# A change to a kernel

A Trainium2 kernel in raw Bass. Each change is traced through the code before it is run; then its result is given, and at the end why.

## The inputs

The reference program's inputs, by name, type and shape:

~~~text
x: float32 [3125, 256]
src: int32 [50000]
dst: int32 [50000]
edge_attr_64: float32 [50000, 64]
edge_weight: float32 [50000]
L0_gnn_W: float32 [256, 256]
L0_gnn_att_src: float32 [8, 32]
L0_gnn_att_dst: float32 [8, 32]
L0_gnn_bias: float32 [256]
L0_gnn_ln_w: float32 [256]
L0_gnn_ln_b: float32 [256]
L0_ffn_router_w: float32 [8, 256]
L0_ffn_w1: float32 [8, 256, 256]
L0_ffn_b1: float32 [8, 256]
L0_ffn_w2: float32 [8, 256, 256]
L0_ffn_b2: float32 [8, 256]
L1_gnn_W1: float32 [256, 576]
L1_gnn_b1: float32 [256]
L1_gnn_W2: float32 [256, 256]
L1_gnn_b2: float32 [256]
L1_gnn_W_ih: float32 [768, 256]
L1_gnn_b_ih: float32 [768]
L1_gnn_W_hh: float32 [768, 256]
L1_gnn_b_hh: float32 [768]
L1_ffn_router_w: float32 [32, 256]
L1_ffn_router_b: float32 [32]
L1_ffn_W1: float32 [32, 256, 64]
L1_ffn_b1: float32 [32, 64]
L1_ffn_W2: float32 [32, 64, 256]
L1_ffn_b2: float32 [32, 256]
L2_gnn_weight: float32 [256, 256]
L2_gnn_bias: float32 [256]
L2_ffn_Wr: float32 [256, 8]
L2_ffn_br: float32 [8]
L2_ffn_W1: float32 [8, 256, 256]
L2_ffn_b1: float32 [8, 256]
L2_ffn_g1: float32 [8, 256]
L2_ffn_be1: float32 [8, 256]
L2_ffn_m1: float32 [8, 256]
L2_ffn_v1: float32 [8, 256]
L2_ffn_W2: float32 [8, 256, 256]
L2_ffn_b2: float32 [8, 256]
L2_ffn_g2: float32 [8, 256]
L2_ffn_be2: float32 [8, 256]
L2_ffn_m2: float32 [8, 256]
L2_ffn_v2: float32 [8, 256]
L2_ffn_Wo: float32 [8, 256, 256]
L2_ffn_bo: float32 [8, 256]
L3_gnn_c1_w1: float32 [256, 256]
L3_gnn_c1_b1: float32 [256]
L3_gnn_c1_w2: float32 [256, 256]
L3_gnn_c1_b2: float32 [256]
L3_gnn_c1_g: float32 [256]
L3_gnn_c1_b: float32 [256]
L3_gnn_bn1_g: float32 [256]
L3_gnn_bn1_b: float32 [256]
L3_gnn_c2_w1: float32 [256, 256]
L3_gnn_c2_b1: float32 [256]
L3_gnn_c2_w2: float32 [256, 256]
L3_gnn_c2_b2: float32 [256]
L3_gnn_c2_g: float32 [256]
L3_gnn_c2_b: float32 [256]
L3_gnn_bn2_g: float32 [256]
L3_gnn_bn2_b: float32 [256]
L3_ffn_gate_w: float32 [256, 16]
L3_ffn_gate_b: float32 [16]
L3_ffn_w1: float32 [16, 256, 512]
L3_ffn_b1: float32 [16, 512]
L3_ffn_w2: float32 [16, 512, 256]
L3_ffn_b2: float32 [16, 256]
L3_ffn_gamma: float32 [256]
L3_ffn_beta: float32 [256]
~~~

## The kernel

This version passes the check below. Parts that the changes do not touch are left out, as marked.

~~~python
# ... lines 1 to 3 stand in the diff
F32 = mybir.dt.float32
I32 = mybir.dt.int32
BF16 = mybir.dt.bfloat16
ALU = mybir.AluOpType
ACT = mybir.ActivationFunctionType
AX = mybir.AxisListType.X
N, D, E = 3125, 256, 50000
P = 125
NB = N // P
K = D // 128
EC = E // P
NT = (E + NB * 127) // 128 + 1
NT += -NT % 32
SLOTS = NT * 128
G = 8
GROUPS = NT // G
U = 4
HEADS, HC = 8, 32
ED = 64
CH = 4
# ... lines 24 to 27 left out
XG = D + 8
def chunk_blocks(c):
    return range(CH * c, min(CH * c + CH, NB))
class Chain:
    def __init__(self, eng, sem, base=0):
        self.eng, self.sem, self.base, self.n = eng, sem, base, 0
        self.meanwhile = None
    def step(self, ins):
        ins.then_inc(self.sem, 1)
        self.n += 1
    def sync(self):
        self.eng.wait_ge(self.sem, self.base + self.n)
    def link(self, ins):
        self.step(ins)
        if self.meanwhile:
            self.meanwhile()
        self.sync()
    def loop(self, i, per):
        body = Chain(self.eng, self.sem, self.base + self.n + i * per)
# ... lines 47 to 59 left out
def phase(nc, name):
    with nc.cleanup_on_exit(), ExitStack() as ctx:
        def sb(what, shape, dt=F32):
            return ctx.enter_context(nc.sbuf_tensor(f"{name}_{what}", shape, dt))
        def sem(what):
            return nc.alloc_semaphore(f"{name}_{what}")
        yield sb, sem
def bc(ap, n):
    return ap.unsqueeze(2).to_broadcast([ap.shape[0], ap.shape[1], n])
def bc_mid(ap, n):
    return ap.unsqueeze(1).to_broadcast([ap.shape[0], n, ap.shape[1]])
def row(ap, n=P):
# ... lines 72 to 80 left out
def place_vectors():
    place, tile, at = {}, 0, 0
    for name, e, f in VECTORS:
        rows = e * f // 128
        if at + rows > 128:
            tile, at = tile + 1, 0
# ... lines 87 to 89 left out
TURNED = [("L1_gnn_W1", 256, 576), ("L0_ffn_router_w", 8, 256)]
# ... lines 91 to 100 left out
AG = 4
AR = 6
ER = 3
def turning(nc, S, A, sb, names):
    natural = {n: sb(n, [128, -(-r // 128), c]) for n, r, c in names}
    turned = {n: sb(n + "_t", [128, -(-c // 128), r]) for n, r, c in names}
    loads, jobs, stores = [], [], []
    for n, r, c in names:
# ... lines 109 to 112 left out
        for a in range(-(-r // 128)):
            for b in range(-(-c // 128)):
                rows, cols = min(128, r - a * 128), min(128, c - b * 128)
# ... lines 116 to 124 left out
class Ranking:
    def __init__(self, S, sb, sem, name, bank, addr, blk):
        self.name, self.bank, self.addr, self.blk = name, bank, addr, blk
        self.key = sb(f"{name}_key", [P, EC])
        self.counted, self.based, self.step = sem(f"{name}_counted"), sem(f"{name}_based"), sem(f"{name}_step")
        self.ge = S.acc[:].rearrange("p t c -> p (t c)").bitcast(BF16)[:, 0:(NB + 1) * EC]\
            .rearrange("p (b e) -> p b e", e=EC)
        self.onehot = S.xn[:].rearrange("p t c -> p (t c)").bitcast(BF16)[:, 0:NB * EC]\
# ... lines 133 to 142 left out
    def dve(self, dve, S, T, meanwhile=None):
        ch = Chain(dve, self.step)
        ge, onehot = self.ge, self.onehot
# ... lines 146 to 195 left out
        self.ch = ch
    def blocks(self, dve, S, T):
        ch = self.ch
# ... lines 199 to 204 left out
    RING = 3
    def __init__(self, S, A, sb, sem):
        self.S, self.A = S, A
        self.addr, self.blk = sb("edge_slot", [P, SC], I32), S.local["src"]
        self.stage, self.pad = sb("edge_stage", [P, self.RING, SG, EW]), sb("edge_pad", [P, EW])
        self.loaded = [sem(f"edge_rows_in{r}") for r in range(self.RING)]
        self.scattered = [sem(f"edge_rows_out{r}") for r in range(self.RING)]
        self.pads_out, self.go = sem("edge_pads_out"), sem("edge_go")
        self.groups, self.columns = 0, 0
# ... lines 214 to 249 left out
def front(nc, S, A, scatter, gat):
    place, ntiles = place_vectors()
    S.column = {name: tile * 128 + at for name, (tile, at, _) in place.items()}
    AGROUPS = EC // AG
    a_src, node, most = gat.a_src, gat.node, gat.most
    with phase(nc, "front") as (sb, sem):
        vec = sb("vec", [128, ntiles, 128])
        turned, loads, jobs, stores = turning(nc, S, A, sb, TURNED)
        vec_zero, consts, pads_set = sem("vec_zero"), sem("consts"), sem("pads_set")
        keys_in, loaded, blocks_turned, blocks_copied, stored = (
            sem(x) for x in ("keys_in", "loaded", "blocks_turned", "blocks_copied", "stored"))
# ... lines 261 to 267 left out
        T = Tables()
        T.one_t, T.ones_p, T.before = sb("one_t", [128, EC]), sb("ones_p", [P, 128]), sb("before", [P, P])
        T.iota_t, T.pad_no = sb("iota_t", [128, NT]), sb("pad_no", [P, PADC])
        T.count, T.total, T.free = sb("count", [P, NB]), sb("total", [128, NB]), sb("free", [128, NB])
        T.tiles_i, T.tiles = sb("tiles_i", [128, NB], I32), sb("tiles", [128, NB])
# ... lines 273 to 276 left out
        src = Ranking(S, sb, sem, "src", 6, scatter.addr, scatter.blk)
# ... lines 278 to 282 left out
        stage = back[0:P, 0:EC, :]
# ... lines 284 to 297 left out
        NW = 5
        work = sb("work", [P, NW, D])
# ... lines 300 to 511 left out
def layer_norm(nc, S, name, turn=True):
# ... lines 513 to 515 left out
        dve_step, var_ready, root_ready = sem("dve_step"), sem("var_ready"), sem("root_ready")
        normed, turned, emptied = sem("blocks_normed"), sem("blocks_turned"), sem("banks_emptied")
# ... lines 518 to 550 left out
def inverse_root(ch, dve, S, src, eps, var, root, inv, var_ready, root_ready, n=1):
# ... lines 552 to 559 left out
class Group:
    def __init__(self, n, slot, turn, least):
        self.n, self.slot, self.turn, self.least = n, slot, turn, least
    def tiles(self):
        return bass.ds(self.n * G, G)
    def next(self):
        return Group(self.n + 1, (self.slot + 1) % U, self.turn + (self.slot + 1) // U, self.least + 1)
    def previous(self):
        return Group(self.n - 1, (self.slot - 1) % U, self.turn + (self.slot - 1) // U, self.least - 1)
    def since(self, back):
        assert isinstance(self.n, int) or self.least >= back
        return self.least >= back
    def tile_since(self, t, back):
        assert isinstance(self.n, int) or self.least * G + t >= back
        return self.least * G + t >= back
def pipeline(eng, *stages, groups=GROUPS):
    def step(i, g):
        for lag, stage in stages:
            n = U * i + (g - lag)
            if not isinstance(i, int):
                stage(Group(n, (g - lag) % U, i + (g - lag) // U, 2 * U + g - lag))
            elif 0 <= n < groups:
                stage(Group(n, n % U, n // U, n))
# ... lines 583 to 590 left out
def gather_groups(pool, ends, table, rows, free, gathered, go, after=None):
# ... lines 592 to 602 left out
def rows_in(q):
    return (q.turn + 1) * 16 * G
def one_hots(dve, S, q, onehot, local, selected):
    dve.tensor_tensor(onehot[:, q.slot % onehot.shape[1]], bc_mid(S.iota[:, 0:P], G), bc(local[:, q.tiles()], P),
                      ALU.is_equal).then_inc(selected, 1)
def even_turn(q):
    return (q.n // 2 + 1) * 16 if isinstance(q.n, int) else (q.turn * (U // 2) + q.slot // 2 + 1) * 16
def accumulate(dve, S, q, ids, width, banks, summed, added, tiles=range(G)):
    for t in tiles:
        b = ids.of(q, t)
        dve.wait_ge(summed, q.n * G + t + 1)
        if q.tile_since(t, 1):
            dve.wait_ge(added, q.n * G + t)
        here = S.acc[:, bass.ds(b, 1), 0:width].rearrange("p a c -> p (a c)")
        dve.tensor_tensor(here, here, S.ps[0:P, t % banks, 0:width], ALU.add).then_inc(added, 1)
def turn(pe, S, q, bank, onehot_b, selected, turned, turned_out, banks=2):
    pe.wait_ge(selected, q.n + 1)
    if q.since(banks):
        pe.wait_ge(turned_out, 2 * (q.n - banks + 1))
    for t in range(G):
        ins = pe.transpose(S.ps[:, bank + q.slot % banks, :].bitcast(BF16)[0:P, t * 128:(t + 1) * 128],
                           onehot_b[:, q.slot % 2, t, :], S.ident_b[:])
    ins.then_inc(turned, 1)
def widen(act, S, q, bank, onehot_b, onehot, onehot_t, turned, turned_out, banks=2):
    act.wait_ge(turned, q.n + 1)
    act.copy(onehot_t[:, q.slot % 2],
             S.ps[:, bank + q.slot % banks, :].bitcast(BF16)[0:P, :].rearrange("p (t e) -> p t e", e=128))\
        .then_inc(turned_out, 1)
    act.copy(onehot[:, q.slot], onehot_b[:, q.slot % 2]).then_inc(turned_out, 1)
class BlockIds:
    def __init__(self, nc, eng, blk):
        self.nc, self.engine, self.blk = nc, eng.engine, blk
    def of(self, q, t):
        if t == 0:
            _, self.values = self.nc.values_load_multi_w_load_instructions(
                self.blk[0:1, q.tiles()], engines=[self.engine], min_val=0, max_val=NB - 1,
                skip_runtime_bounds_check_because="the sort counts the starts of blocks 1 to NB - 1 that lie at or "
                                                  "below the tile, so the id lies in 0 to NB - 1")
        return self.values[t]
# ... lines 642 to 651 left out
def gat(nc, S, A, tables, edges):
    ends, local, blk = S.end["dst"], S.local["dst"], S.blk["dst"]
# ... lines 654 to 656 left out
    with phase(nc, "gat") as (sb, sem):
        dve_step = sem("dve_step")
        ch = Chain(None, dve_step)
        gathered = [sem(f"max_gathered{u}") for u in range(U)]
        go, far_ready, masked, rounded, spread, reduced, merged = (
            sem(f"max_{x}") for x in ("go", "far_ready", "masked", "rounded", "spread", "reduced", "merged"))
        with nc.Block() as block, ExitStack() as ctx:
            def mb(what, shape, dt=F32):
                return ctx.enter_context(nc.sbuf_tensor(f"gat_{what}", shape, dt))
# ... lines 666 to 692 left out
                    def stage(q):
                        dve.wait_ge(spread, q.n * G + t + 1)
                        k = 2 * (t % 4)
                        dve.tensor_reduce(red[:, q.slot, t, :],
                                          S.ps[0:P, k:k + 2, :].rearrange("p k (h e) -> p (k h) e", e=128),
                                          AX, ALU.max).then_inc(reduced, 1)
                    return stage
                def merge(t):
                    def stage(q):
                        b = ids.of(q, t)
                        dve.wait_ge(reduced, q.n * G + t + 1)
                        if q.tile_since(t, 1):
                            dve.wait_ge(merged, q.n * G + t)
                        here = at_block(most, b)
                        dve.tensor_tensor(here, here, red[:, q.slot, t, :], ALU.max).then_inc(merged, 1)
# ... lines 708 to 729 left out
        gathered = [sem(f"gathered{u}") for u in range(U)]
        go, selected, turned, turned_out, looked_up, scoring = (
            sem(x) for x in ("go", "selected", "turned", "turned_out", "looked_up", "scoring"))
        shifted, weighted, scaled, summed, added, self_ready, self_exp, nodes_ready = (
            sem(x) for x in ("shifted", "weighted", "scaled", "summed", "added", "self_ready", "self_exp",
                             "nodes_ready"))
        with nc.Block() as block, ExitStack() as ctx:
            def mb(what, shape, dt=F32):
                return ctx.enter_context(nc.sbuf_tensor(f"gat_{what}2", shape, dt))
# ... lines 739 to 774 left out
                def scale(q):
                    dve.wait_ge(weighted, q.n + 1)
                    v = rows[:, q.slot, :, 0:D].rearrange("e t (h c) -> e t h c", h=HEADS)
                    wt = rows[:, q.slot, :, D:XG].unsqueeze(3).to_broadcast([128, G, HEADS, HC])
                    dve.tensor_tensor(v, v, wt, ALU.mult).then_inc(scaled, 1)
# ... lines 780 to 787 left out
                def weigh(q):
                    act.wait_ge(shifted, q.n + 1)
                    act.activation(rows[:, q.slot, :, D:XG], score[:, q.slot % 2], ACT.Exp).then_inc(weighted, 1)
# ... lines 791 to 796 left out
                def total(q):
                    pe.wait_ge(scaled, q.n + 1)
                    for t in range(G):
                        if q.tile_since(t, 4):
                            pe.wait_ge(added, q.n * G + t - 3)
                        pe.matmul(S.ps[0:P, t % 4, 0:XG], onehot[:, q.slot, t, :], rows[:, q.slot, t, :],
                                  start=True, stop=True).then_inc(summed, 1)
# ... lines 804 to 815 left out
        with nc.Block() as block, ExitStack() as ctx:
            stats = ctx.enter_context(nc.sbuf_tensor("gat_stats", [P, NB, 6], F32))
            mv = ctx.enter_context(nc.sbuf_tensor("gat_mv", [P, NB, 2], F32))
            var, root, inv = (ctx.enter_context(nc.sbuf_tensor(f"gat_{x}", [P, NB], F32)) for x in ("var", "root", "inv"))
# ... lines 820 to 856 left out
def expert_weights(nc, S, A, name, n, rule, weights, bias, comb, comb_t, b2=None, target=None, base=None,
                   picked=None, edges=None):
# ... lines 859 to 864 left out
        col, pair = sb("col", [P, NB]), sb("pair", [P, NB, 2])
        if picked:
            at_f, pair = picked
        dve_step, act_step = sem("dve_step"), sem("act_step")
        loaded, product, exp_ready, exp_done, combined, turned, emptied, biased, added = (
            sem(x) for x in ("loaded", "product", "exp_ready", "exp_done", "combined", "turned", "emptied",
                             "biased", "added"))
# ... lines 872 to 993 left out
        fetched, go, pe_go = sem("constants_fetched"), sem("go"), sem("pe_go")
        loaded = [sem(f"weights_loaded{h}") for h in range(2)]
        done = [sem(f"weights_used{h}") for h in range(2)]
        first, hidden, middle, hidden2, last, added, masks, masked_sem = (
            sem(x) for x in ("first", "hidden", "middle", "hidden2", "last", "added", "masks", "masked"))
# ... lines 999 to 1188 left out
    def __init__(self, function, bias, scale=None):
        self.function, self.tables = function, [bias] + ([scale] if scale else [])
    def apply(self, act, out, in_, mine):
        scale = {"scale": mine[1]} if len(mine) > 1 else {}
# ... lines 1193 to 1212 left out
def mpnn(nc, S, A):
    ends, local, blk = S.end["src"], S.local["src"], S.blk["src"]
    w1t = S.turned["L1_gnn_W1"]
    with phase(nc, "mpnn") as (sb, sem):
        own = sb("own", [P, NB, 3, D], BF16)
        loaded, product, split, out_own, out_other, stored, back_in, taken = (
            sem(x) for x in ("loaded", "product", "split", "out_own", "out_other", "stored", "back_in", "taken"))
        with nc.Block() as block, ExitStack() as ctx:
# ... lines 1221 to 1223 left out
            back = ctx.enter_context(nc.sbuf_tensor("mpnn_back", [128, NT, 2], F32))
# ... lines 1225 to 1273 left out
        gathered = [sem(f"gathered{u}") for u in range(U)]
        edges_in = [sem(f"edges_in{u}") for u in range(2)]
        (go, selected, turned, turned_out, widened, products, messages, joined, rectified, summed, added, ready) = (
            sem(x) for x in ("go", "selected", "turned", "turned_out", "widened", "products", "messages", "joined",
                             "rectified", "summed", "added", "ready"))
        with nc.Block() as block, ExitStack() as ctx:
            def mb(what, shape, dt=F32):
                return ctx.enter_context(nc.sbuf_tensor(f"mpnn_{what}", shape, dt))
# ... lines 1282 to 1305 left out
                def select(q):
                    if q.since(2):
                        dve.wait_ge(widened, q.n - 1)
                    one_hots(dve, S, q, onehot_b, local, selected)
                def message(t):
                    def stage(q):
                        half, m = t // (G // 2), t % (G // 2)
                        if m == 0:
                            dve.wait_ge(edges_in[half], 16 * (q.n + 1))
                        dve.wait_ge(products, q.n * G + t + 1)
                        v = edge[:, half, m, :]
                        dve.tensor_tensor(v, v, S.ps[:, 2 + t % PB, 0:D], ALU.add).then_inc(messages, 1)
                    return stage
                def join(half):
                    def stage(q):
                        if half == 0:
                            dve.wait_ge(gathered[q.slot], rows_in(q))
                        at = slice(half * (G // 2), (half + 1) * (G // 2))
                        dve.wait_ge(messages, q.n * G + at.stop)
                        v = rows[:, q.slot, at, 0:D]
                        dve.tensor_tensor(v, v, edge[:, half], ALU.add).then_inc(joined, 1)
# ... lines 1327 to 1389 left out
def gru(nc, S, A):
    with phase(nc, "gru") as (sb, sem):
# ... lines 1392 to 1397 left out
        (loaded, dve_step, turned, turned_out, aggregated, agg_out, gates, gates_out, sig, cand, tanh) = (
            sem(x) for x in ("loaded", "dve_step", "turned", "turned_out", "aggregated", "agg_out", "gates",
                             "gates_out", "sigmoids", "candidates", "tanhs"))
        with nc.Block() as block:
# ... lines 1402 to 1453 left out
            def _(act):
                for s in range(NB + 4):
                    if s < NB:
# ... lines 1457 to 1461 left out
                        act.copy(degree[:, s % 2, :], S.ps[0:1, s % 2, K * P:(K + 1) * P]).then_inc(turned_out, 1)
# ... lines 1463 to 1506 left out
def ffn1(nc, S, A):
    n = 32
    with phase(nc, "ffn1") as (sb, sem):
# ... lines 1510 to 1512 left out
        with phase(nc, "ffn1m") as (sb2, sem2):
            comb_b = sb2("comb_b", [n, N], BF16)
            sel = sb2("sel", [n, n // 2, 128], BF16)
            steps, zeroed, ready = sem2("steps"), sem2("zeroed"), sem2("ready")
            with nc.Block() as block:
# ... lines 1518 to 1526 left out
                def _(dve):
                    dve.tensor_copy(comb_b[:], comb_t[:]).then_inc(ready, 1)
                    dve.wait_ge(ready, 1)
# ... lines 1530 to 1532 left out
            def last(e):
                v = A["L1_ffn_W2"].rearrange("(q j) h d -> q (j h) d", j=2)
                pick = v[bass.ds(e, 1)] if not isinstance(e, int) else v[e:e + 1]
                return pick.rearrange("a p d -> p a d")
            experts(nc, S, "experts1", n // 2, first, None, last, 128,
                    Layer(ACT.Relu, (S.pcol, S.column["L1_ffn_b1"])), None, comb, S.acc, masked=(sel, comb_b))
            with nc.Block() as block:
                @block.vector
# ... lines 1541 to 1560 stand in the diff
    c.link(tt(s2, s2, rd, ALU.mult))
    c.link(ts(s, s2, 1e-18, None, ALU.max))
    def series():
        c.link(ts(s2m, s2, 0.05, None, ALU.min))
        c.link(ts(r1, s2m, 1.0 / 11, None, ALU.mult))
        c.link(stt(r1, r1, 1.0 / 9, s2m, ALU.add, ALU.mult))
# ... lines 1567 to 1581 left out
    c.link(ts(m, p, -1.0, 1.0, ALU.mult, ALU.add))
    c.link(dve.reciprocal(m, m))
    c.link(stt(p, p, 1.0, m, ALU.add, ALU.mult))
    ask(ACT.Ln, p, p, 1.0, last_of_series)
    c.link(stt(r2, p, 0.5, m, ALU.mult, ALU.mult))
    c.link(tt(r2, r2, r1, ALU.subtract))
# ... lines 1588 to 1596 stand in the diff
    c.link(ts(r1, s2m, 1.0 / 11, None, ALU.mult))
    for k in (9, 7, 5, 3):
        c.link(stt(r1, r1, 1.0 / k, s2m, ALU.add, ALU.mult))
    c.link(ts(r1, r1, 1.0, None, ALU.add))
    c.link(ts(p, s, 1.0 - 2.0 ** -23, None, ALU.min))
    c.link(ts(m, p, -1.0, 1.0, ALU.mult, ALU.add))
    c.link(dve.reciprocal(m, m))
    c.link(stt(p, p, 1.0, m, ALU.add, ALU.mult))
    ask(ACT.Ln, p, p, 1.0)
    c.link(dve.reciprocal(m, s))
    c.link(stt(r2, p, 0.5, m, ALU.mult, ALU.mult))
    c.link(tt(r2, r2, r1, ALU.subtract))
    c.link(ts(m, s2, 0.04, None, ALU.is_gt))
    c.link(tt(r2, r2, m, ALU.mult))
# ... lines 1611 to 1766 stand in the diff
        v, cols = sb("v", [P, NB, D]), sb("cols", [P, 18, NB])
        uT = sb("uT", [128, 2, K, P])
        junk = sb("junk", [P, D])
        tiny = sb("tiny", [P, 12])
        loaded, u_ready, turned, turned_out, product, emptied = (
            sem(x) for x in ("loaded", "u_ready", "turned", "turned_out", "product", "emptied"))
        jobs = []
        with nc.Block() as block:
# ... lines 1775 to 1780 left out
            def _(dve):
                ch = Chain(dve, dve_step)
                tt, ts, stt = dve.tensor_tensor, dve.tensor_scalar, dve.scalar_tensor_tensor
                acc = S.acc[:, :, 0:D]
                x2, V, Y, X, n2, n1, c1, c2, rd, p, m, un, pn, at, g, s2m, r1, r2 = (cols[:, k, :] for k in range(18))
                def ask(func, out, in_, scale):
                    jobs.append((func, out, in_, scale))
                    dve.sem_inc(act_ask, 1)
                    dve.wait_ge(act_done, len(jobs))
                def dots(out, a, b):
                    for t in range(NB):
                        ch.link(dve.tensor_tensor_reduce(junk[:], a[:, t, :], b[:, t, :], 1.0, 0.0, ALU.mult, ALU.add,
                                                         out[:, t:t + 1]))
# ... lines 1794 to 1809 left out
                def combine(out, a, b):
# ... lines 1811 to 1813 left out
                    for t in range(NB):
                        bt = b[:, t, :] if b is not bias else bias[:]
                        ch.step(stt(out[:, t, :], bt, c2[:, t:t + 1], out[:, t, :], ALU.mult, ALU.add))
                    ch.sync()
                def scale(y, by):
# ... lines 1819 to 1831 stand in the diff
                ch.link(tt(g, g, un, ALU.mult))
                ask(ACT.Tanh, g, g, 0.5)
                ch.link(dve.reciprocal(m, un))
                ch.link(tt(g, g, m, ALU.mult))
                scale(acc, g)
                dots(V, S.xn, acc)
# ... lines 1838 to 1886 left out
            def _(act):
                for n, (func, out, in_, scale) in enumerate(jobs[:4]):
                    act.wait_ge(act_ask, n + 1)
                    act.activation(out, in_, func, scale=scale).then_inc(act_done, 1)
# ... lines 1891 to 1896 left out
                for n, (func, out, in_, scale) in enumerate(jobs[4:]):
                    act.wait_ge(act_ask, 4 + n + 1)
                    act.activation(out, in_, func, scale=scale).then_inc(act_done, 1)
# ... lines 1900 to 1920 left out
def ffn2(nc, S, A):
    n = 8
    with phase(nc, "ffn2") as (sb, sem):
# ... lines 1924 to 1927 left out
        with phase(nc, "ffn2a") as (sb2, sem2):
            tmp = sb2("tmp", [128, 2, 3, 2 * n])
            dve_step, ask, done = sem2("dve_step"), sem2("ask"), sem2("done")
            with nc.Block() as block:
# ... lines 1932 to 1937 left out
                def _(dve):
                    ch = Chain(dve, dve_step)
                    for l in range(2):
                        b, g, be, m, var = (S.pcol[:, S.column[f"L2_ffn_{x}{l + 1}"]:S.column[f"L2_ffn_{x}{l + 1}"] + 2 * n]
                                            for x in ("b", "g", "be", "m", "v"))
                        bias, scale = aff[:, l, 0, :], aff[:, l, 1, :]
# ... lines 1944 to 1962 left out
def column_norm(ch, dve, src, stats, mv, sem_ask, sem_done, count, eps, gamma, beta, tmp, affine):
    for k in range(K):
        for c in range(NCHUNK):
            at = CH * c * P
# ... lines 1967 to 1981 left out
def hyperconv(nc, S, A, n, hT):
    ends, local, blk = S.end["dst"], S.local["dst"], S.blk["dst"]
# ... lines 1984 to 2022 left out
            def mb(what, shape, dt=F32):
                return ctx.enter_context(nc.sbuf_tensor(f"conv{n}_{what}", shape, dt))
# ... lines 2025 to 2033 left out
                def select(q):
                    if q.since(U):
                        dve.wait_ge(weighted, (q.n - U + 1) * G)
                    dve.tensor_copy(wts[:, q.slot], S.edge_w[:, q.tiles()]).then_inc(selected, 1)
                    dve.tensor_tensor(onehot_b[:, q.slot], bc_mid(S.iota[:, 0:P], G), bc(local[:, q.tiles()], P),
                                      ALU.is_equal).then_inc(selected, 1)
# ... lines 2040 to 2044 left out
                def weigh(q):
                    act.wait_ge(selected, 2 * q.n + 2)
                    if q.since(U):
                        act.wait_ge(summed, (q.n - U + 1) * G)
                    for t in range(G):
                        act.activation(weight_of[:, q.slot, t, :], onehot_b[:, q.slot, t, :], ACT.Copy,
                                       scale=wts[:, q.slot, t:t + 1]).then_inc(weighted, 1)
# ... lines 2052 to 2054 left out
                def total(q):
                    pe.wait_ge(gathered[q.slot], rows_in(q))
                    for t in range(G):
                        pe.wait_ge(weighted, q.n * G + t + 1)
                        if q.since(1):
                            pe.wait_ge(added, q.n * G + t - 7)
                        pe.matmul(S.ps[0:P, t, 0:D], weight_of[:, q.slot, t, :], rows[:, q.slot, t, :],
                                  start=True, stop=True).then_inc(summed, 1)
# ... lines 2063 to 2066 left out
            def mb(what, shape, dt=F32):
                return ctx.enter_context(nc.sbuf_tensor(f"conv{n}_{what}", shape, dt))
# ... lines 2069 to 2153 left out
def sort_picks(nc, S, A, key, expert_of, node_of, pick_of, w2, w2_in):
    PC, T = 2 * NB, PICK_TILES
    HALF = NE3 // 2
# ... lines 2157 to 2251 left out
def picked_experts(nc, S, A, expert_of, node_of, pick_of, w2, w2_in):
# ... lines 2253 to 2255 left out
    with phase(nc, "mlp") as (sb, sem):
# ... lines 2257 to 2275 left out
        with nc.Block() as block:
# ... lines 2277 to 2285 left out
            def _(pool):
                def gather(q):
# ... lines 2288 to 2292 left out
                    pool.indirect_dma_start(
                        out=rows[:, q.slot, :], out_offset=None, in_=S.rows_b,
                        in_offset=bass.IndirectOffsetOnAxis(ap=gi[:, q.slot, 0:1], axis=0)).then_inc(gathered[q.slot], 16)
# ... lines 2296 to 2355 left out
            def _(dve):
                def fetch(q):
# ... lines 2358 to 2360 left out
                    dve.tensor_copy(bias[:, q.slot, :],
                                    S.pcol[:, bass.ds(e * KF + first_bias, KF)]).then_inc(bias_in, 1)
                def evacuate(q):
                    dve.wait_ge(second, q.n + 1)
                    if q.since(U):
                        dve.wait_ge(stored[q.slot], q.turn * 16)
                    dve.tensor_copy(y[:, q.slot, :], S.ps[:, 4 + q.slot % 2, 0:D]).then_inc(evacuated, 1)
                run(dve, (0, fetch), (2, evacuate))
def ffn3(nc, S, A, out):
    n = NE3
    with phase(nc, "ffn3") as (sb, sem):
        at_f, pair = sb("experts_of", [P, NB, 2]), sb("weights_of", [P, NB, 2])
# ... lines 2373 to 2383 left out
        with phase(nc, "weigh") as (sb2, sem2):
            z = sb2("z", [P, NB, 2, D])
            loaded, weighed = sem2("loaded"), sem2("weighed")
            with nc.Block() as block:
# ... lines 2388 to 2393 left out
                def _(dve):
                    dve.wait_ge(loaded, 16)
                    for j in range(2):
                        if j:
                            dve.wait_ge(weighed, NB)
                        for t in range(NB):
                            dve.scalar_tensor_tensor(S.acc[:, t, 0:D], z[:, t, j, :], pair[:, t, j:j + 1],
                                                     S.acc[:, t, 0:D], ALU.mult, ALU.add).then_inc(weighed, 1)
                    dve.wait_ge(weighed, 2 * NB)
    with phase(nc, "final") as (sb, sem):
# ... lines 2404 to 2406 left out
        loaded, dve_step, var_ready, root_ready, finished, stored = (
            sem(x) for x in ("loaded", "dve_step", "var_ready", "root_ready", "finished", "stored"))
        with nc.Block() as block:
            @block.sync
            def _(sp):
# ... lines 2412 to 2414 left out
                sp.dma_start(out.rearrange("(t p) c -> p t c", p=P), S.x[:]).then_inc(stored, 16)
                sp.wait_ge(stored, 16)
# ... lines 2417 to 2429 left out
                ch.link(dve.tensor_tensor(S.x[:], S.x[:], y, ALU.add))
                dve.sem_inc(finished, 1)
def plan(nc, S, A, out):
    return [
        lambda: up_to_messages(nc, S, A),
        lambda: layer_norm(nc, S, "ln2"),
# ... lines 2436 to 2442 stand in the diff
        lambda: layer_norm(nc, S, "ln6"),
        lambda: hypergraph(nc, S, A),
        lambda: layer_norm(nc, S, "ln7"),
        lambda: ffn3(nc, S, A, out),
    ]
def build(nc, A, out):
    S = Shared()
    with ExitStack() as ctx:
        def sb(name, shape, dt=F32):
            return ctx.enter_context(nc.sbuf_tensor(name, shape, dt))
# ... lines 2453 to 2488 left out
~~~

## The check

Each version is built for the chip and then run in the instruction-level simulator with its race detector on. The run must end, and the outputs must be finite and agree with the reference within bounds. A version can fail by a data race, a semaphore race, a deadlock, NaN or inf, wrong values, a read of memory that it has not written, or a refusal by the build. The simulator fills memory that was never written with NaN and refuses most reads of bytes that still belong to an earlier tile.

## Change 1, to the kernel above

~~~diff
--- before.py
+++ after.py
@@ -1,3 +1,4 @@
+import itertools
 from contextlib import ExitStack, contextmanager
 import concourse.bass as bass
 from concourse import mybir
@@ -1541,20 +1542,20 @@
                 def _(dve):
                     ch = Chain(dve, steps)
                     ch.link(dve.scalar_tensor_tensor(S.x[:], S.acc[:, :, 0:D], 0.0, S.x[:], ALU.max, ALU.add))
-def coefficients(c, dve, b, X, Y, V, w, ask):
+def coefficients(c, dve, b, X, Y, V, w, own_share, ask):
     tt, ts, stt = dve.tensor_tensor, dve.tensor_scalar, dve.scalar_tensor_tensor
     den, rd, A, B, s2, s2m, r1, s, p, m, r2, cw, large = (b(k) for k in range(13))
-    c.step(stt(A, V, -2.0, Y, ALU.mult, ALU.add))
+    c.step(stt(A, V, 2.0, Y, ALU.mult, ALU.subtract))
     c.step(ts(B, X, -1.0, 1.0, ALU.mult, ALU.add))
     c.link(tt(den, X, Y, ALU.mult))
-    c.step(tt(s2, A, X, ALU.add))
+    c.step(tt(s2, X, A, ALU.subtract))
     c.link(stt(den, V, -2.0, den, ALU.mult, ALU.add))
     c.step(ts(rd, den, 1.0, MIN_NORM, ALU.add, ALU.max))
     c.step(ts(s2, s2, 0.0, None, ALU.max))
     c.link(ts(den, den, 1.0, 0.0, ALU.add, ALU.max))
     c.step(ts(cw, B, MIN_NORM, None, ALU.max))
     c.link(dve.reciprocal(rd, rd))
-    c.step(ts(A, A, 1.0, None, ALU.add))
+    c.step(ts(own_share, A, -1.0, None, ALU.add))
     c.link(tt(den, den, rd, ALU.mult))
     c.step(tt(cw, cw, w, ALU.mult))
     c.link(tt(s2, s2, den, ALU.mult))
@@ -1588,9 +1589,6 @@
     c.link(tt(r2, r2, large, ALU.mult))
     c.link(tt(r1, r1, r2, ALU.add))
     c.link(tt(cw, cw, r1, ALU.mult))
-    c.step(stt(A, A, -1.0, cw, ALU.mult, ALU.mult))
-    c.link(tt(B, B, cw, ALU.mult))
-    return A, B
 def artanh_ratio(c, dve, s2, s, s2m, r1, p, m, r2, ask):
     tt, ts, stt = dve.tensor_tensor, dve.tensor_scalar, dve.scalar_tensor_tensor
     c.link(ts(s2m, s2, 0.05, None, ALU.min))
@@ -1611,156 +1609,219 @@
     c.link(tt(r1, r1, r2, ALU.add))
 def hyperbolic(nc, S, A):
     ends, local, blk = S.end["dst"], S.local["dst"], S.blk["dst"]
-    FILL_EVERY = 2
-    COEF = 41
+    W = 2 * G
+    NS = NT // W
+    RING = 3
+    COEF = 38
     with phase(nc, "hyp") as (sb, sem):
-        dve_step, act_ask, act_done = sem("dve_step"), sem("act_ask"), sem("act_done")
+        dve_step = sem("dve_step")
         ch = Chain(None, dve_step)
         with ExitStack() as ctx:
-            nodes = ctx.enter_context(nc.sbuf_tensor("hyp_nodes", [P, NB, D + 8], F32))
+            nodes = ctx.enter_context(nc.sbuf_tensor("hyp_nodes", [P, NB, D + 1], F32))
             junk = ctx.enter_context(nc.sbuf_tensor("hyp_junk", [128, 2, D], F32))
             stored, filled = sem("stored"), sem("filled")
             with nc.Block() as block:
                 @block.sync
                 def _(sp):
                     sp.wait_ge(filled, 1)
-                    sp.dma_start(S.rows.rearrange("(t p) c -> p t c", p=P), nodes[:]).then_inc(stored, 16)
+                    sp.dma_start(S.rows_c.rearrange("(t p) c -> p t c", p=P), nodes[:]).then_inc(stored, 16)
                     sp.wait_ge(stored, 16)
                 @block.vector
                 def _(dve):
                     ch.eng = dve
                     ch.step(dve.memset(S.acc[:], 0.0))
-                    ch.step(dve.tensor_copy(nodes[:, :, 0:D], S.xn[:]))
-                    ch.link(dve.memset(nodes[:, :, D:], 0.0))
+                    ch.link(dve.tensor_copy(nodes[:, :, 0:D], S.xn[:]))
                     for t in range(NB):
                         ch.link(dve.tensor_tensor_reduce(junk[0:P, t % 2, :], S.xn[:, t, :], S.xn[:, t, :], 1.0, 0.0,
                                                          ALU.mult, ALU.add, nodes[:, t, D:D + 1]))
                     ch.sync()
                     dve.sem_inc(filled, 1)
-            gathered = [sem(f"gathered{u}") for u in range(U)]
-            (go, selected, turned, turned_out, looked_up, dotted, ready, scaled, summed, added,
-             coef_step) = (
-                sem(x) for x in ("go", "selected", "turned", "turned_out", "looked_up", "dotted",
-                                 "coefs_ready", "scaled", "summed", "added", "coef_step"))
+            gathered = [sem(f"gathered{u}") for u in range(2 * RING)]
+            (go, selected, turned, opened, looked_up, columns_in, dotted, own_in, act_ask, act_done, coef_step, ready,
+             weighed, summed, added) = (
+                sem(x) for x in ("go", "selected", "turned", "opened", "looked_up", "columns_in", "dotted", "own_in",
+                                 "act_ask", "act_done", "coef_step", "coefs_ready", "weighed", "summed", "added"))
             jobs = []
             with nc.Block() as block, ExitStack() as ctx2:
                 def mb(what, shape, dt=F32):
                     return ctx2.enter_context(nc.sbuf_tensor(f"hyp_{what}", shape, dt))
-                rows = mb("rows", [128, U, G, XG])
-                onehot_b, onehot = mb("onehot_b", [128, 2, G, P], BF16), mb("onehot", [128, U, G, P])
-                onehot_t = mb("onehot_t", [P, 2, G, 128])
-                X, V = mb("X", [128, 2, G]), mb("V", [128, 2, G])
-                Y, wts = mb("Y", [128, 2, G]), mb("wts", [128, 2, G])
-                cols = mb("cols", [128, 2, 13, G])
-                LB = 3
+                rows = mb("rows", [128, RING, W, D + 1])
+                onehot_b = mb("onehot_b", [128, RING, W, P], BF16)
+                room = S.xT[:].rearrange("p k n -> p (k n)")
+                weight_of = room[:, 0:W * P].rearrange("p (t e) -> p t e", e=P)
+                onehot_t = room[0:P, W * P:W * (P + 128)].rearrange("p (t e) -> p t e", e=128)
+                X, V = mb("X", [128, 2, W]), mb("V", [128, 2, W])
+                Y, wts = mb("Y", [128, 2, W]), mb("wts", [128, 2, W])
+                cols = mb("cols", [128, 2, 13, W])
+                LB = 4
+                def bank_of(t):
+                    return S.ps[:, 4 + t % LB, 0:D + 1]
+                def blocks_of(eng, k):
+                    _, values = nc.values_load_multi_w_load_instructions(
+                        blk[0:1, k * W:(k + 1) * W], engines=[eng.engine], min_val=0, max_val=NB - 1,
+                        skip_runtime_bounds_check_because="the sort counts the starts of blocks 1 to NB - 1 that lie at "
+                                                          "or below the tile, so the id lies in 0 to NB - 1")
+                    return values
                 @block.gpsimd
                 def _(pool):
-                    gather_groups(pool, ends, S.rows, rows, summed, gathered, go)
+                    for n in range(GROUPS):
+                        u, k = n % (2 * RING), n // 2
+                        if n >= 2 * RING:
+                            pool.wait_ge(summed, (n - 2 * RING + 1) * G)
+                        for t in range(G):
+                            pool.indirect_dma_start(
+                                out=rows[:, k % RING, (n % 2) * G + t, :], out_offset=None, in_=S.rows_c,
+                                in_offset=bass.IndirectOffsetOnAxis(ap=ends[:, n * G + t:n * G + t + 1], axis=0))\
+                                .then_inc(gathered[u], 16)
                 @block.vector
                 def _(dve):
-                    ids = BlockIds(nc, dve, blk)
-                    def columns(q):
-                        h = q.slot % 2
-                        dve.wait_ge(gathered[q.slot], rows_in(q))
-                        dve.tensor_copy(wts[:, h], S.edge_w[:, q.tiles()]).then_inc(dotted, 1)
-                        dve.tensor_copy(Y[:, h], rows[:, q.slot, :, D]).then_inc(dotted, 1)
-                    def dot(q, t):
-                        h = q.slot % 2
-                        dve.wait_ge(looked_up, q.n * G + t + 1)
-                        src = S.ps[:, 5 + t % LB, 0:D + 1]
-                        dve.tensor_copy(X[:, h, t:t + 1], src[:, D:D + 1]).then_inc(dotted, 1)
-                        if t >= 2:
-                            dve.wait_ge(dotted, 2 * (q.n * (G + 1) + t))
-                        elif q.since(1):
-                            dve.wait_ge(dotted, 2 * (q.n * (G + 1) + t - 1))
-                        dve.tensor_tensor_reduce(junk[:, t % 2, :], src[:, 0:D], rows[:, q.slot, t, 0:D],
-                                                 1.0, 0.0, ALU.mult, ALU.add, V[:, h, t:t + 1]).then_inc(dotted, 1)
-                    def coefs(q):
-                        h = q.slot % 2
-                        add = [lambda t=t: accumulate(dve, S, q.previous(), ids, D + 1, 4, summed, added, [t])
-                               for t in range(G)] if q.since(1) else []
-                        more = not isinstance(q.n, int) or q.n + 1 < GROUPS
-                        dots = [lambda t=t: dot(q.next(), t) for t in range(G)] if more else []
-                        gaps = iter(add[:4] + dots[:LB] + add[4:] + dots[LB:])
+                    def select(k):
+                        if k >= RING:
+                            dve.wait_ge(turned, 2 * (k - RING + 1))
+                            dve.wait_ge(weighed, (k - RING + 1) * W)
+                        dve.tensor_tensor(onehot_b[:, k % RING], bc_mid(S.iota[:, 0:P], W),
+                                          bc(local[:, k * W:(k + 1) * W], P), ALU.is_equal).then_inc(selected, 1)
+                    def columns(k):
+                        for u in range(2):
+                            dve.wait_ge(gathered[(2 * k + u) % (2 * RING)], 16 * G * (k // RING + 1))
+                        dve.tensor_copy(wts[:, k % 2], S.edge_w[:, k * W:(k + 1) * W]).then_inc(columns_in, 1)
+                        dve.tensor_copy(Y[:, k % 2], rows[:, k % RING, :, D]).then_inc(columns_in, 1)
+                    def dot(k, t):
+                        n = k * W + t
+                        dve.wait_ge(own_in, n + 1)
+                        if n >= 2:
+                            dve.wait_ge(dotted, n - 1)
+                        dve.tensor_tensor_reduce(junk[:, t % 2, :], bank_of(t)[:, 0:D], rows[:, k % RING, t, 0:D],
+                                                 1.0, 0.0, ALU.mult, ALU.add, V[:, k % 2, t:t + 1]).then_inc(dotted, 1)
+                    def add(k, t, b):
+                        n = k * W + t
+                        dve.wait_ge(summed, n + 1)
+                        if n >= 1:
+                            dve.wait_ge(added, n)
+                        here = S.acc[:, bass.ds(b, 1), 0:D + 1].rearrange("p a c -> p (a c)")
+                        dve.tensor_tensor(here, here, S.ps[0:P, t % 2, 0:D + 1], ALU.add).then_inc(added, 1)
+                    def coefs(k):
+                        h = k % 2
+                        sums = [lambda t=t, b=b: add(k - 1, t, b) for t, b in enumerate(blocks_of(dve, k - 1))] \
+                            if k >= 1 else [None] * W
+                        dots = [lambda t=t: dot(k + 1, t) for t in range(W)] if k + 1 < NS else []
+                        gaps = iter([work for pair in itertools.zip_longest(sums, dots) for work in pair])
                         def fill():
                             work = next(gaps, None)
                             if work:
                                 work()
-                        def fill_some():
-                            if c.n % FILL_EVERY == 0:
-                                fill()
-                        c = Chain(dve, coef_step, q.n * COEF)
-                        c.meanwhile = fill_some
+                        c = Chain(dve, coef_step, k * COEF)
+                        c.meanwhile = fill
                         asked = [0]
                         def ask(func, out, in_, scale, gap):
-                            if isinstance(q.n, int) and q.n < 2:
+                            if k < 2:
                                 jobs.append((func, out, in_, scale))
                             asked[0] += 1
                             dve.sem_inc(act_ask, 1)
                             gap()
-                            dve.wait_ge(act_done, q.n * 3 + asked[0])
-                        dve.wait_ge(dotted, 2 * (q.n + 1) * (G + 1))
-                        if more:
-                            columns(q.next())
-                        al, be = coefficients(c, dve, lambda k: cols[:, h, k, :], X[:, h], Y[:, h], V[:, h], wts[:, h],
-                                              ask)
-                        c.link(dve.tensor_copy(rows[:, q.slot, :, D], al))
+                            dve.wait_ge(act_done, k * 3 + asked[0])
+                        dve.wait_ge(columns_in, 2 * (k + 1))
+                        dve.wait_ge(dotted, (k + 1) * W)
+                        dve.wait_ge(own_in, (k + 1) * W)
+                        if k + 1 < NS:
+                            columns(k + 1)
+                        coefficients(c, dve, lambda j: cols[:, h, j, :], X[:, h], Y[:, h], V[:, h], wts[:, h],
+                                     rows[:, k % RING, :, D], ask)
                         dve.sem_inc(ready, 1)
                         for work in gaps:
-                            work()
+                            if work:
+                                work()
                         assert c.n == COEF, c.n
-                    def first_dots(q):
-                        if isinstance(q.n, int) and q.n == 0:
-                            columns(q)
-                            for t in range(G):
-                                dot(q, t)
-                    pipeline(dve, (0, lambda q: one_hots(dve, S, q, onehot_b, local, selected)),
-                             (0, first_dots), (1, coefs))
-                    accumulate(dve, S, Group(GROUPS - 1, (GROUPS - 1) % U, GROUPS // U, GROUPS - 1), ids, D + 1, 4,
-                               summed, added)
+                    select(0)
+                    columns(0)
+                    for t in range(W):
+                        dot(0, t)
+                    for k in range(NS):
+                        if k + 1 < NS:
+                            select(k + 1)
+                        coefs(k)
+                    for t, b in enumerate(blocks_of(dve, NS - 1)):
+                        add(NS - 1, t, b)
                 @block.scalar
                 def _(act):
-                    def answer(q):
-                        h = q.slot % 2
-                        for n, (func, out, in_, scale) in enumerate(jobs[3 * h:3 * h + 3]):
-                            act.wait_ge(act_ask, q.n * 3 + n + 1)
-                            act.activation(out, in_, func, scale=scale).then_inc(act_done, 1)
-                        act.wait_ge(ready, q.n + 1)
-                        for t in range(G):
-                            v = rows[:, q.slot, t, 0:D]
-                            act.activation(v, v, ACT.Copy, scale=cols[:, h, 3, t:t + 1]).then_inc(scaled, 1)
-                    pipeline(act, (0, lambda q: widen(act, S, q, 4, onehot_b, onehot, onehot_t, turned, turned_out, 1)),
-                             (1, answer))
+                    def open_half(k, half):
+                        act.wait_ge(turned, 2 * k + half + 1)
+                        if k >= 1:
+                            act.wait_ge(looked_up, (k - 1) * W + (half + 1) * G)
+                        act.copy(onehot_t[:, half * G:(half + 1) * G, :],
+                                 S.ps[:, 2 + half, :].bitcast(BF16)[0:P, :].rearrange("p (t e) -> p t e", e=128))\
+                           .then_inc(opened, 1)
+                    def own(k, t):
+                        n = k * W + t
+                        act.wait_ge(looked_up, n + 1)
+                        act.copy(X[:, k % 2, t:t + 1], bank_of(t)[:, D:D + 1]).then_inc(own_in, 1)
+                    def weigh(k, t):
+                        if t == 0:
+                            act.wait_ge(ready, k + 1)
+                        if k >= 1:
+                            act.wait_ge(summed, (k - 1) * W + t + 1)
+                        act.activation(weight_of[:, t, :], onehot_b[:, k % RING, t, :], ACT.Copy,
+                                       scale=cols[:, k % 2, 11, t:t + 1]).then_inc(weighed, 1)
+                    def answer(k, n):
+                        func, out, in_, scale = jobs[3 * (k % 2) + n]
+                        act.wait_ge(act_ask, k * 3 + n + 1)
+                        act.activation(out, in_, func, scale=scale).then_inc(act_done, 1)
+                    answers = {3: 0, 5: 1, 9: 2}
+                    for half in range(2):
+                        open_half(0, half)
+                    for t in range(W):
+                        own(0, t)
+                    for k in range(NS):
+                        if k + 1 < NS:
+                            for half in range(2):
+                                open_half(k + 1, half)
+                        for t in range(W):
+                            if k >= 1:
+                                weigh(k - 1, t)
+                            if k + 1 < NS:
+                                own(k + 1, t)
+                            if t in answers:
+                                answer(k, answers[t])
+                    for t in range(W):
+                        weigh(NS - 1, t)
                 @block.tensor
                 def _(pe):
-                    ids = BlockIds(nc, pe, blk)
-                    def look_up(tiles):
-                        def stage(q):
-                            if tiles[0] == 0:
-                                pe.wait_ge(turned_out, 2 * q.n + 2)
-                            for t in tiles:
-                                b = ids.of(q, t)
-                                if t >= LB:
-                                    pe.wait_ge(dotted, 2 * (q.n * (G + 1) + t - LB + 2))
-                                elif q.since(1):
-                                    before = t + LB if t + 2 * LB >= G else t + 2 * LB
-                                    pe.wait_ge(dotted, 2 * (q.n * (G + 1) - (G + 1) + before + 2))
-                                pe.matmul(S.ps[:, 5 + t % LB, 0:D + 1], onehot_t[:, q.slot % 2, t, :],
-                                          nodes[:, bass.ds(b, 1), 0:D + 1].rearrange("p a c -> p (a c)"),
-                                          start=True, stop=True).then_inc(looked_up, 1)
-                        return stage
-                    def total(tiles):
-                        def stage(q):
-                            for t in tiles:
-                                pe.wait_ge(scaled, q.n * G + t + 1)
-                                if q.tile_since(t, 4):
-                                    pe.wait_ge(added, q.n * G + t - 3)
-                                pe.matmul(S.ps[0:P, t % 4, 0:D + 1], onehot[:, q.slot, t, :],
-                                          rows[:, q.slot, t, 0:D + 1], start=True, stop=True).then_inc(summed, 1)
-                        return stage
-                    pipeline(pe, (0, lambda q: turn(pe, S, q, 4, onehot_b, selected, turned, turned_out, 1)),
-                             (2, total(range(4))), (0, look_up(range(LB))),
-                             (2, total(range(4, G))), (0, look_up(range(LB, G))))
+                    def turn_half(k, half):
+                        if half == 0:
+                            pe.wait_ge(selected, k + 1)
+                        if k >= 1:
+                            pe.wait_ge(opened, 2 * (k - 1) + half + 1)
+                        for t in range(G):
+                            ins = pe.transpose(S.ps[:, 2 + half, :].bitcast(BF16)[0:P, t * 128:(t + 1) * 128],
+                                               onehot_b[:, k % RING, half * G + t, :], S.ident_b[:])
+                        ins.then_inc(turned, 1)
+                    def look_up(k, t, b):
+                        n = k * W + t
+                        if t % G == 0:
+                            pe.wait_ge(opened, 2 * k + t // G + 1)
+                        if n >= LB:
+                            pe.wait_ge(dotted, n - LB + 1)
+                        pe.matmul(bank_of(t), onehot_t[:, t, :],
+                                  nodes[:, bass.ds(b, 1), :].rearrange("p a c -> p (a c)"),
+                                  start=True, stop=True).then_inc(looked_up, 1)
+                    def total(k, t):
+                        n = k * W + t
+                        pe.wait_ge(weighed, n + 1)
+                        if n >= 2:
+                            pe.wait_ge(added, n - 1)
+                        pe.matmul(S.ps[0:P, t % 2, 0:D + 1], weight_of[:, t, :], rows[:, k % RING, t, :],
+                                  start=True, stop=True).then_inc(summed, 1)
+                    for k in range(-1, NS + 1):
+                        new = k + 1 < NS
+                        if new:
+                            for half in range(2):
+                                turn_half(k + 1, half)
+                            blocks = blocks_of(pe, k + 1)
+                        for t in range(W):
+                            if k >= 1:
+                                total(k - 1, t)
+                            if new:
+                                look_up(k + 1, t, blocks[t])
     with phase(nc, "hypn") as (sb, sem):
         dve_step, act_ask, act_done = sem("dve_step"), sem("act_ask"), sem("act_done")
         w, bias = sb("w", [128, K, D]), sb("bias", [P, D])
@@ -1819,13 +1880,14 @@
                     for t in range(NB):
                         ch.step(ts(y[:, t, :], y[:, t, :], by[:, t:t + 1], None, ALU.mult))
                     ch.sync()
+                dots(x2, S.xn, S.xn)
+                ch.link(ts(g, x2, -1.0, 1.0, ALU.mult, ALU.add))
+                scale(acc, g)
                 for t in range(NB):
                     ch.step(stt(acc[:, t, :], S.xn[:, t, :], S.acc[:, t, D:D + 1], acc[:, t, :], ALU.mult, ALU.add))
                 ch.sync()
                 dots(n2, acc, acc)
-                dots(x2, S.xn, S.xn)
                 norm(un, n2, p, m)
-                ch.link(ts(g, x2, -1.0, 1.0, ALU.mult, ALU.add))
                 ch.link(ts(g, g, MIN_NORM, None, ALU.max))
                 ch.link(dve.reciprocal(g, g))
                 ch.link(ts(g, g, 2.0, MIN_NORM, ALU.mult, ALU.max))
@@ -2436,7 +2498,7 @@
         lambda: mpnn(nc, S, A),
         lambda: layer_norm(nc, S, "ln3"),
         lambda: ffn1(nc, S, A),
-        lambda: layer_norm(nc, S, "ln4"),
+        lambda: layer_norm(nc, S, "ln4", turn=False),
         lambda: hyperbolic(nc, S, A),
         lambda: layer_norm(nc, S, "ln5"),
         lambda: ffn2(nc, S, A),
~~~

### Trace

1. The diff in order.
 - Import: `itertools`.
 - `coefficients`: `A` changes sign, `own_share` is written directly, the closing products with `A` and `B` go.
 - `hyperbolic`: tile groups of `W = 16`, `RING = 3`, `COEF = 38`; `nodes` narrows to D+1; the table becomes `S.rows_c`.
 - Buffers: `rows`, `onehot_b`, columns of width W; `weight_of` and `onehot_t` move into `S.xT`. Banks 0–1 hold sums, 2–3 transposes, 4–7 look-ups.
 - New semaphores `opened`, `columns_in`, `own_in`, `weighed`; the engine programs are rewritten.
 - "hypn": `g = 1 - x2` is formed early and scales `acc`.
 - `plan`: ln4 takes `turn=False`.

2. Sizes. E=50000, NB=25 give (50000+3175)//128+1 = 416 = NT, already a multiple of 32. So NS=26, GROUPS=52, with no remainder.
 - Old group buffers: 33792+4000+16000+8192+832+256 = 63072 bytes; `nodes` 26400.
 - New: 49344+12000+1664+512 = 63520; `nodes` 25700. The total falls by 252 bytes.
 - `room` holds K·N = 6250 elements per partition; the two views need 16·(125+128) = 4048. They do not overlap: `weight_of` ends at 2000, where `onehot_t` begins.

3. Is the algebra kept? Old: al = -(1+Y-2V)·cw and be = (1-X)·cw. New: `A` = 2V-Y, `own_share` = A-1 = -(1+Y-2V), and s2 = X-A = X+Y-2V. The matmul weights by cw (index 11 in the list of 13) and sums cw·y and cw·own_share. The factor 1-X belongs to the destination node, so `scale(acc, g)` applies it once, before `S.acc[:, t, D:D + 1]` times xn is added; that term carries no such factor in the old form either. `g` is used again after `norm(un, n2, p, m)`, whose scratch arguments are p and m; its body is left out. The values agree.

4. Does the chain count hold? The old COEF 41 included the closing step, the closing link and the `tensor_copy` link. All three are gone: 38. `own_share` replaces one step by one step. Its write precedes several links that sync it before `dve.sem_inc(ready, 1)`.

5. Rows ring. Gather n≥6 waits `summed` ≥ (n-5)·8. For n=6 that is 8: totals of the first half of k=0 are done, and those follow `weighed`, `ready` and all of coefs(0), so dots and the share column are finished. `gathered[u]` gains 128 per use; k=3 waits 16·8·2=256. The next 128 on that semaphore cannot start before the earlier wait has been passed. `Y` is copied from column D before the share overwrites it: `dve.wait_ge(columns_in, 2 * (k + 1))`. This closes.

6. PSUM banks. Look-up n writes bank 4+n%4 after `dotted` ≥ n-3, so dot n-4 has finished. Dot n waits `own_in` ≥ n+1, so the ScalarE read is over before the VectorE read of that bank; the Trainium skill's PSUM page counts two engines reading one bank as a collision, and this wait prevents it. Total n waits `added` ≥ n-1, so add n-2 has left its bank. Transpose of k waits `opened` ≥ 2(k-1)+half+1, and the copy waits `turned` ≥ 2k+half+1. At 8·128 bf16 the output fills exactly 2048 bytes. Bank order holds.

7. Other reuse.
 - `onehot_t`: `open_half(k)` waits `looked_up` ≥ (k-1)·16+8 or +16, so that half's readers are done.
 - `weight_of[t]`: weigh(k) waits `summed` ≥ (k-1)·16+t+1.
 - `onehot_b`: select(3) waits `turned` ≥ 2 and `weighed` ≥ 16.
 - `junk`: dot n waits `dotted` ≥ n-1.
 - X half: own(k+1) comes after weigh(k-1,0), which waits `ready` ≥ k, so coefs(k-1) has read it.
 - `cols` for k=25: are the weigh(23) reads done? select(26) is absent, but coefs(24) ran every add(23,t), which waits `summed`, which follows `weighed`. Ordered at the tail too.

8. Can the three answers deadlock? ScalarE answers after own(k+1,t) at t=3, 5, 9. Gaps run s0,d0,s1,d1…
 - Ask 0: visible links before it are den, den, den, rd, den, s2, s2, s: eight gaps, up to s3,d3. They need weigh and own of t≤3, both ahead of answer 0.
 - In turn, own(k+1,3) needs look-up 3 behind total(k-1,3), which needs adds 0 and 1: done in the first three gaps.
 - Ask 1 allows at most 12 gaps before its increment and needs 7; ask 2 allows 20 and needs 15. Visible series links (three or more) run after the first increment. The lines around the asks (1567–1581) are left out, so this limit is not fully checkable; the exact fit at ask 0 suggests a schedule derived from the counts.
 - `ready` is raised before leftover gaps; ScalarE is past answer 2 by then, so they drain.

9. Start and end. k=0: sums are `None`, so gaps are empty or dots only. PE runs k=-1 (look-ups 0) to 26 (totals 25). ScalarE ends with weigh(25), VectorE with add(25,·). The last look-up total is 416 and the last `added` 416. For k≥2 `jobs` repeats with parity, which matches `cols[:, h]`.

10. Start of select(k+1), middle trip k=10: it waits `weighed` ≥ 9·16, that is weigh(8,15), issued in ScalarE trip 9 and dependent on totals of 7 and look-ups of 10, whose dots ran in coefs(9). No cycle.

11. `go` is no longer used by the gathers; the table store finished under `sp.wait_ge(stored, 16)` in the earlier block. `S.rows_c` is not defined in the printed lines; its width must be 257. Whether hypn reads `S.xT`, now not turned by ln4, lies in left-out lines; the printed part uses its own `uT`.

12. Operand legality: fp32 weights and rows into a 257-wide bank slice, ScalarE copies PSUM to SBUF with a [128,1] scale, GpSimd touches no PSUM. Sixteen block ids per load double the live registers; no printed line shows a limit.

13. Weighing: no printed fault. The riskiest new access is the interleaved add/dot work before the asks, closed at ask 0 by eight gaps against `answers = {3: 0, ...}`; the remaining doubt is in the hidden asks and `S.rows_c`. The forecast is a pass.

Verdict before the run: it passes the check (chance of passing: 75 in 100).

### Result

The version passed the check. It also gave the right result on a Trainium2 chip.

## Why change 1 passed

A near version failed with a data race:

~~~text
PsumBankConflict: PSUM bank conflict (core 0): DVE READ(ps) and the earlier Activation READ(ps) both use PSUM bank 4, partitions 0-31, and nothing orders them: the earlier instruction is Activation instruction #1449 and engine DVE is only synchronized with Activation instructions through #1447.
Prior Instruction I-37271 : ACT TensorCopy wait:S[hyp_looked_up]>=1 out=[dt.float32@hyp_X_set:[[32, 128], [1, 1]]] in=[dt.float32@ps_set+2304:[[4096, 128], [1, 1]]]  update:S[hyp_own_in]++1
[cut]
~~~

From that version to this one:

~~~diff
--- before.py
+++ after.py
@@ -1689,5 +1689,5 @@
                     def dot(k, t):
                         n = k * W + t
-                        dve.wait_ge(looked_up, n + 1)
+                        dve.wait_ge(own_in, n + 1)
                         if n >= 2:
                             dve.wait_ge(dotted, n - 1)
@@ -1704,7 +1704,7 @@
                         h = k % 2
                         sums = [lambda t=t, b=b: add(k - 1, t, b) for t, b in enumerate(blocks_of(dve, k - 1))] \
-                            if k >= 1 else []
+                            if k >= 1 else [None] * W
                         dots = [lambda t=t: dot(k + 1, t) for t in range(W)] if k + 1 < NS else []
-                        gaps = iter([work for pair in itertools.zip_longest(sums, dots) for work in pair if work])
+                        gaps = iter([work for pair in itertools.zip_longest(sums, dots) for work in pair])
                         def fill():
                             work = next(gaps, None)
@@ -1730,5 +1730,6 @@
                         dve.sem_inc(ready, 1)
                         for work in gaps:
-                            work()
+                            if work:
+                                work()
                         assert c.n == COEF, c.n
                     select(0)
@@ -1801,5 +1802,4 @@
                         if n >= LB:
                             pe.wait_ge(dotted, n - LB + 1)
-                            pe.wait_ge(own_in, n - LB + 1)
                         pe.matmul(bank_of(t), onehot_t[:, t, :],
                                   nodes[:, bass.ds(b, 1), :].rearrange("p a c -> p (a c)"),
~~~

The easiest place to break is banks 4 to 7. ScalarE copies column D in `own`, and VectorE reduces columns 0 to D-1 of the same bank in `dot`. Both are reads, but the Trainium skill's PSUM page counts two engines on one bank and quadrant as a collision, reads against reads included; the message applies the same rule. `dve.wait_ge(own_in, n + 1)` puts the copy before the reduction.

The near version waited on `looked_up` there, which released both readers at once. Its message shows an ACT copy into `hyp_X`, waiting `S[hyp_looked_up]>=1`, against a DVE read of bank 4, most likely the reduction of `dot(0, 0)`. Its extra `own_in` wait in `look_up` ordered only the next write. That wait is now implied: `dotted` at n-3 means `dot` n-4 ran, after `own` n-4.

The new wait ties VectorE to ScalarE's order, so dropping the `if work` filter from `gaps` matters too (`zip_longest` pads with `None` even where `sums` is `[]`). With the filter kept, the fifth gap at k=0 would be `dot(1, 4)`, needing `own_in` 21; ScalarE stops after 20 at answer 0, whose ask comes only after eight gaps. That would deadlock (not run). With the `None` entries kept, eight gaps reach only `dot(1, 3)`.

The trace in hindsight. The forecast was right. Step 6 decided it: "Dot n waits `own_in` ≥ n+1" is the line that separates this version from the near one. Step 8 counted the other risk correctly: eight gaps before ask 0, reaching d3. For k=0 that count holds only through the `None` entries; step 9 mentions them without drawing this out. On recount, one detail is false: step 12 gives the PSUM copies a [128,1] scale, but `open_half` and `own` copy without one; the scale belongs to `weigh`, which reads `onehot_b` in SBUF. The verdict does not rest on it. Steps 2 (the shape of `S.xT`), 8 (asks 1 and 2), and 11 (`S.rows_c`, `S.xT` in hypn) rested on left-out lines; step 8's "suggests a schedule derived from the counts" was a guess. The pass settles these doubts for the simulated run, as does the right result for the chip run.

To carry over. When two engines read the same PSUM bank, check for a wait that orders the reads, not only the following write. When a wait is moved to a semaphore another engine raises between answers, recount the fill work issued before each ask, first trip included.
